# A change to a kernel

A Trainium2 kernel in raw Bass. Each change is traced through the code before it is run; then its result is given, and at the end why.

## The inputs

From the reference program:

~~~python
kernel_name = 'mk_macaron_d2_jaxref_r8_04b47e'
~~~

The reference program's inputs, by name, type and shape:

~~~text
L0_attn_x: float32 [8, 1024, 128]
L0_attn_W_in: float32 [128, 512]
L0_attn_conv_w: float32 [256, 1, 4]
L0_attn_W_x: float32 [256, 32]
L0_attn_W_dt: float32 [16, 256]
L0_attn_b_dt: float32 [256]
L0_attn_W_Bp: float32 [16, 256]
L0_attn_D_param: float32 [256]
L0_attn_W_out: float32 [256, 128]
L0_ffn_ln_w: float32 [128]
L0_ffn_Wg: float32 [128, 8]
L0_ffn_bg: float32 [8]
L0_ffn_W1a: float32 [8, 128, 512]
L0_ffn_b1a: float32 [8, 512]
L0_ffn_W1b: float32 [8, 128, 512]
L0_ffn_b1b: float32 [8, 512]
L0_ffn_W2: float32 [8, 512, 128]
L0_ffn_b2: float32 [8, 128]
L1_attn_in_proj_w: float32 [512, 128]
L1_attn_conv_w: float32 [256, 1, 4]
L1_attn_conv_b: float32 [256]
L1_attn_x_proj_w: float32 [192, 64]
L1_attn_dt_proj_w: float32 [256, 16]
L1_attn_dt_proj_b: float32 [256]
L1_attn_A_log: float32 [256, 16]
L1_attn_Dskip: float32 [256]
L1_attn_out_proj_w: float32 [128, 256]
L1_ffn_router_w: float32 [8, 128]
L1_ffn_w1: float32 [8, 128, 512]
L1_ffn_w2: float32 [8, 512, 128]
~~~

## The kernel

This version passes the check below. Parts that the changes do not touch are left out, as marked.

~~~python
import numpy as np
import concourse.bass as bass
from concourse import mybir
from contextlib import ExitStack, contextmanager
F32 = mybir.dt.float32
BF16 = mybir.dt.bfloat16
I32 = mybir.dt.int32
ALU = mybir.AluOpType
ACT = mybir.ActivationFunctionType
AX = mybir.AxisListType
P = 128
D = 128
SEQS = 8
SEQ = 1024
TOK = SEQS * SEQ
NT = TOK // P
E = 8
F = 512
FC = F // P
BLK = 256
NBLK = (2 * TOK + E * (BLK - 1)) // BLK
ROWS = NBLK * BLK
# ... lines 23 to 25 left out
RMS_EPS = float(np.finfo(np.float32).eps)
GRP = 4
EARLY = 3
NG = NT // GRP
# ... lines 30 to 36 left out
def two_slot_loop(eng, n, step):
    step(0, 0)
    step(1, 1)
    with eng.Fori(0, (n - 2) // 2) as i:
        step(i * 2 + 2, 0)
        step(i * 2 + 3, 1)
def slots_loop(eng, n, slots, step):
    for t in range(slots):
        step(t, t)
    with eng.Fori(1, n // slots) as i:
        for t in range(slots):
            step(i * slots + t, t)
def at(t, size=1):
    return slice(t * size, (t + 1) * size) if isinstance(t, int) else bass.ds(t * size, size)
# ... lines 51 to 54 left out
    def link(ins):
        count[0] += 1
        ins.then_inc(sem, 1)
        eng.wait_ge(sem, count[0])
    return link
@contextmanager
def layer_semaphores(nc):
    before = nc.snapshot_sems()
    yield
    nc.all_engine_barrier()
    nc.clear_and_free_semaphores(nc.allocated_since(before))
    nc.all_engine_barrier()
def load_and_constants(nc, c, x_dram):
    with ExitStack() as ctx:
        c.x_loaded = [nc.alloc_semaphore(f"x_loaded{q}") for q in range(NG // 2)]
        pool_step = nc.alloc_semaphore("const_pool_step")
# ... lines 71 to 77 stand in the diff
        beyond_i = ctx.enter_context(nc.sbuf_tensor("beyond_i", [P, ROWS // P], I32))
        block = ctx.enter_context(nc.Block())
        x_v = x_dram.rearrange("b s d -> (b s) d").rearrange("(j p) d -> p j d", p=P)
        @block.sync
        def _(sp):
            for q in range(NG // 2):
                sp.dma_start(c.x[:, at(q, 2 * GRP), :], x_v[:, at(q, 2 * GRP), :]).then_inc(c.x_loaded[q], 16)
        @block.gpsimd
        def _(pool):
            link = chain(pool, pool_step)
            link(nc.gpsimd.memset(c.ident[:, :], 0.0))
            link(nc.gpsimd.affine_select(out=c.ident[:, :], in_=c.ident[:, :], compare_op=ALU.not_equal,
                                         fill=1.0, base=0, pattern=[[-1, P]], channel_multiplier=1))
            link(nc.gpsimd.memset(c.earlier[:, :], 0.0))
            link(nc.gpsimd.affine_select(out=c.earlier[:, :], in_=c.earlier[:, :], compare_op=ALU.is_gt,
                                         fill=-1.0, base=0, pattern=[[1, P]], channel_multiplier=-1))
            link(nc.gpsimd.memset(c.ones_bf[:, :], 1.0))
            link(nc.gpsimd.memset(c.ones_f[:, :], 1.0))
            link(nc.gpsimd.memset(c.restart[:, :, :], 1.0))
# ... lines 97 to 103 stand in the diff
            link(nc.gpsimd.iota(beyond_i[:, :], pattern=[[P, ROWS // P]], base=2 * TOK, channel_multiplier=1))
        @block.vector
        def _(dve):
            dve.wait_ge(pool_step, 15)
            nc.vector.tensor_copy(c.expert_id[:, :, :], iota_i[:, :, :])
            nc.vector.tensor_copy(c.row_code[:, :], row_i[:, :])
            nc.vector.tensor_copy(c.block_row[:, :], blk_i[:, :])
            nc.vector.tensor_copy(c.low[:, :, :], low_i[:, :, :])
            nc.vector.tensor_copy(c.high[:, :, :], high_i[:, :, :])
            nc.vector.tensor_copy(c.tile_code[:, :, :, :], tile_i[:, :, :, :])
            nc.vector.tensor_copy(c.beyond[:, :], beyond_i[:, :])
def moe(nc, c, tag, gated, w, rows_before=False, by_token=False, cuts=(), add=0, pace=2, out=None):
    PACK = 3 * F + 2 * FC + D if gated else 2 * F
    W1A, W1B, B1A, B1B = 0, F, 2 * F, 2 * F + FC
    W2 = 2 * F + 2 * FC if gated else F
    B2 = W2 + F
    ends = tuple(cuts) + (NT,)
    S = len(ends)
    with ExitStack() as ctx:
        def sb(name, shape, dt=F32):
            return ctx.enter_context(nc.sbuf_tensor(f"{tag}_{name}", shape, dt))
# ... lines 125 to 127 left out
        gate_w = sb("gate_w", [D, E])
        weight, get_i = c.weight, c.get_i
        source = sb("source", [P, ROWS // P], I32)
        block_pack = sb("block_pack", [P, NBLK + 2], I32)
        w_loaded = sem("w_loaded")
        gate_loaded = sem("gate_loaded")
        if by_token:
            target = sb("target", [P, ROWS // P], I32)
        if gated:
            ln_w = sb("ln_w", [P, 1])
            gate_b = sb("gate_b", [P, E])
        packs_3d = packs[:, :, :]
        def loads(sp):
            for name, off, width in w["up"] + [(v, W2 + k * D, D) for k, v in enumerate(w["down"])]:
                sp.dma_start(packs_3d[:, :, off:off + width], name).then_inc(w_loaded, 16)
            if gated:
# ... lines 144 to 146 left out
                sp.dma_start(packs_3d[:, :, B2:B2 + D], w["b2"].rearrange("(a e) d -> a e d", a=1).to_broadcast([P, E, D])).then_inc(w_loaded, 16)
        DEEP = 8
        with ExitStack() as rc:
            def rsb(name, shape, dt=F32):
                return rc.enter_context(nc.sbuf_tensor(f"{tag}_{name}", shape, dt))
# ... lines 152 to 157 left out
            if not gated:
# ... lines 159 to 162 left out
            pos_i = rsb("pos_i", [P, 2, NT], I32)
            low_i = rsb("low_i", [P, 2, NT], I32)
            high_i = rsb("high_i", [P, 2, NT], I32)
            low = rsb("low", [P, NG, 2, GRP], BF16)
            high = rsb("high", [P, NG, 2, GRP], BF16)
# ... lines 168 to 171 left out
            xcT = rsb("xcT", [D, 2, GRP * P])
            L = rsb("L", [P, NT, E])
            oh = [rsb(f"oh{k}", [P, NT, E]) for k in range(2)]
            t8 = rsb("t8", [P, NT, E])
            u8 = rsb("u8", [P, NT, E])
            chosen = rsb("chosen", [P, NT, E], BF16)
            m = [rsb(f"m{k}", [P, NT]) for k in range(2)]
            place = rsb("place", [P, NT, E])
            shifted = [rsb(f"shifted{i}", [P, E, NT]) for i in range(2)] if S > 1 else None
            over = rsb("over", [P, E, NT])
            ind = rsb("ind", [P, NT])
            rank = rsb("rank", [P, NT])
            keep = rsb("keep", [P, NT])
            cum = rsb("cum", [P, E, NT])
            upto = rsb("upto", [P, S, E])
            upto_i = rsb("upto_i", [P, S, E], I32)
            size = rsb("size", [P, S, E])
# ... lines 189 to 197 stand in the diff
            tot_ps = rc.enter_context(nc.psum_tensor(f"{tag}_tot", [P, NT * E], F32))
            src_ps = rc.enter_context(nc.psum_tensor(f"{tag}_src", [P, 2, ROWS // P], F32))
            lps3 = lps[:, :].rearrange("p (t e) -> p t e", e=E)
            by_expert = [v[:, :].rearrange("p (e t) -> p e t", e=E) for v in (pre_ps, tot_ps)]
            def rsem(name):
                return nc.alloc_semaphore(f"{tag}_{name}")
            dve_step = rsem("route_dve_step")
            transposed = rsem("transposed")
            copied = rsem("copied")
            logits_done = rsem("logits_done")
            logits_shifted = rsem("logits_shifted")
            exp_done = rsem("exp_done")
            chosen_ready = rsem("chosen_ready")
            counted = rsem("counted")
            xs_ready = rsem("xs_ready")
            xs_stored = [rsem(f"xs_stored{u}") for u in range(DEEP)]
            stat_done, moments_done, spread_ready = rsem("stat_done"), rsem("moments_done"), rsem("spread_ready")
            root_ready, scale_step, scales_ready = rsem("root_ready"), rsem("scale_step"), rsem("scales_ready")
            self_added = rsem("self_added")
            rows_here = [rsem(f"rows_here{u}") for u in range(4)]
            rows_added = rsem("rows_added")
# ... lines 219 to 224 stand in the diff
            block = rc.enter_context(nc.Block())
            @block.vector
            def _(dve):
                link = chain(dve, dve_step)
                gain, guard = (1.0 + RMS_EPS, RMS_EPS * LN_EPS) if gated else (1.0, LN_EPS)
                def add_rows(g):
                    dve.wait_ge(rows_here[g % 4], (g // 4 + 1) * 32)
                    for k in range(2):
                        if k == 1:
                            dve.wait_ge(rows_added, g * 2 * GRP + GRP)
                        for j in range(GRP):
                            t = g * GRP + j
                            nc.vector.scalar_tensor_tensor(
                                out=c.x[:, at(t), :], in0=got[:, g % 4, k, j, :].unsqueeze(1), scalar=weight[k][:, at(t)],
# ... lines 239 to 252 left out
                    nc.vector.tensor_scalar(spread[:, cols], moments[:, cols, 1], gain, guard, ALU.mult, ALU.add).then_inc(spread_ready, 1)
                def scales(n):
                    cols = at(n, 2 * GRP)
                    dve.wait_ge(root_ready, n + 1)
                    nc.vector.reciprocal(rstd[:, cols], spread[:, cols]).then_inc(scale_step, 1)
                    dve.wait_ge(scale_step, n * 2 + 1)
                    nc.vector.scalar_tensor_tensor(out=shift[:, cols], in0=moments[:, cols, 0], scalar=-1.0, in1=rstd[:, cols],
                                                   op0=ALU.mult, op1=ALU.mult).then_inc(scales_ready, 1)
                    if not gated:
                        nc.vector.tensor_scalar(own_gain[:, cols], rstd[:, cols], 0.5, 1.0, ALU.mult, ALU.add).then_inc(scales_ready, 1)
# ... lines 263 to 307 stand in the diff
                    dve.wait_ge(exp_done, 1)
                    link(nc.vector.tensor_scalar(keep[:, :], rank[:, :], 1.0, None, ALU.add))
                    link(nc.vector.reciprocal(keep[:, :], keep[:, :]))
                    link(nc.vector.tensor_scalar(weight[0][:, :], keep[:, :], 0.5, None, ALU.mult))
                    link(nc.vector.tensor_tensor(weight[1][:, :], weight[0][:, :], rank[:, :], ALU.mult))
                else:
                    link(nc.vector.tensor_tensor(ind[:, :], m[0][:, :], m[1][:, :], ALU.add))
                    link(nc.vector.reciprocal(keep[:, :], ind[:, :]))
                    for k in range(2):
                        link(nc.vector.scalar_tensor_tensor(out=weight[k][:, :], in0=m[k][:, :], scalar=0.5,
                                                            in1=keep[:, :], op0=ALU.mult, op1=ALU.mult))
                dve.wait_ge(counted, 1)
                link(nc.vector.tensor_tensor_scan(cum[:, :, :].rearrange("p e t -> p (e t)"), c.restart[:, :, :].rearrange("p e t -> p (e t)"),
                                                  tot_ps[:, :], 0.0, ALU.mult, ALU.add))
                for i, end in enumerate(ends):
                    if gated:
                        link(nc.vector.tensor_scalar(upto_i[:, i, :], cum[:, :, end - 1], float(BLK - 1), None, ALU.add))
                    else:
                        link(nc.vector.tensor_scalar(upto_i[:, i, :], cum[:, :, end - 1], float(CAP), float(BLK - 1), ALU.min, ALU.add))
                link(nc.vector.tensor_tensor(cum[:, :, :], cum[:, :, :], by_expert[0], ALU.add))
                link(nc.vector.tensor_scalar(upto_i[:, :, :], upto_i[:, :, :], BLK.bit_length() - 1, BLK.bit_length() - 1,
# ... lines 329 to 331 left out
                if S > 1:
                    link(nc.vector.tensor_tensor(size[:, 1:S, :], upto[:, 1:S, :], upto[:, 0:S - 1, :], ALU.subtract))
                link(nc.vector.tensor_tensor_scan(run_end[:, :, :].rearrange("p i e -> p (i e)"), c.ones_f[:, 0:S * E],
                                                  size[:, :, :].rearrange("p i e -> p (i e)"), 0.0, ALU.mult, ALU.add))
                link(nc.vector.tensor_tensor(offset[:, :, :], run_end[:, :, :], upto[:, :, :], ALU.subtract))
                if S > 1:
                    link(nc.vector.tensor_tensor(further[:, 1:S, :], offset[:, 1:S, :], offset[:, 0:S - 1, :], ALU.subtract))
                def over_tiles(v):
                    return v.unsqueeze(2).to_broadcast([P, E, NT])
                if not gated:
                    link(nc.vector.tensor_scalar(over[:, :, :], cum[:, :, :], float(CAP), DROPPED, ALU.is_ge, ALU.mult))
                    link(nc.vector.tensor_tensor(cum[:, :, :], cum[:, :, :], over[:, :, :], ALU.add))
                for i in range(1, S):
                    link(nc.vector.tensor_tensor(over[:, :, :], cum[:, :, :], over_tiles(upto[:, i - 1, :]), ALU.is_ge))
# ... lines 346 to 348 left out
                if S > 1:
                    link(nc.vector.tensor_tensor(cum[:, :, :], cum[:, :, :], shifted[(S - 1) % 2][:, :, :], ALU.add))
                link(nc.vector.tensor_tensor(place[:, :, :], cum[:, :, :].rearrange("p e t -> p t e"),
                                             offset[:, 0, :].unsqueeze(1).to_broadcast([P, NT, E]), ALU.add))
                for k in range(2):
                    link(nc.vector.tensor_tensor(t8[:, :, :], oh[k][:, :, :], place[:, :, :], ALU.mult))
                    link(nc.vector.tensor_reduce(pos[:, k, :], t8[:, :, :], AX.X, ALU.add))
                link(nc.vector.tensor_copy(pos_i[:, :, :], pos[:, :, :]))
                if not by_token:
                    for k in range(2):
                        link(nc.vector.scalar_tensor_tensor(out=get_i[k][:, :], in0=pos[:, k, :], scalar=DROPPED,
                                                            in1=pos[:, k, :], op0=ALU.is_lt, op1=ALU.mult))
                link(nc.vector.tensor_scalar(high_i[:, :, :], pos_i[:, :, :], P.bit_length() - 1, None, ALU.logical_shift_right))
                link(nc.vector.tensor_scalar(low_i[:, :, :], pos_i[:, :, :], P - 1, None, ALU.bitwise_and))
                link(nc.vector.tensor_copy(high[:, :, :, :], high_i[:, :, :].rearrange("p k (g j) -> p g k j", j=GRP)))
                link(nc.vector.tensor_copy(low[:, :, :, :], low_i[:, :, :].rearrange("p k (g j) -> p g k j", j=GRP)))
                for g in range(NG):
                    wait(dve, marks_used, g - 1)
                    nc.vector.tensor_tensor(is_high[:, g % 2, :, :, :], c.high[:, :, :].unsqueeze(1).to_broadcast([P, GRP, ROWS // P, 2]),
                                            over_columns(high[:, g, :, :], ROWS // P), ALU.is_equal).then_inc(high_ready, 1)
                    nc.vector.tensor_tensor(is_low[:, g % 2, :, :, :], c.low[:, :, :].unsqueeze(1).to_broadcast([P, GRP, P, 2]),
                                            over_columns(low[:, g, :, :], P), ALU.is_equal).then_inc(low_ready, 1)
                    dve.wait_ge(high_ready, g + 1)
                    nc.vector.tensor_tensor(coded[:, g % 2, 0, :, :, :], is_high[:, g % 2, :, :, :],
                                            over_columns(c.tile_code[:, g, :, :], ROWS // P), ALU.mult).then_inc(tiles_coded, 1)
                if not gated:
# ... lines 375 to 388 stand in the diff
                link(nc.vector.tensor_tensor(value, value, src_ps[:, 1, :], ALU.add))
# ... lines 390 to 395 stand in the diff
                    link(nc.vector.tensor_tensor(target[:, :], code, padding, ALU.add))
            @block.tensor
            def _(pe):
                pe.wait_ge(gate_loaded, 48 if gated else 16)
                def turn(g):
                    pe.wait_ge(xs_ready, g * GRP + GRP)
                    wait(pe, copied, g - 1)
                    for k in range(GRP):
                        ins = nc.tensor.transpose(tps[g % 2][:, at(k, P)], xs[:, g % DEEP, k, :], c.ident[:, :])
                    ins.then_inc(transposed, 1)
                def logits(g):
                    pe.wait_ge(copied, g + 1)
                    for k in range(GRP):
                        ins = nc.tensor.matmul(lps[:, at(g * GRP + k, E)], xcT[:, g % 2, at(k, P)], gate_w[:, :],
                                               start=True, stop=True)
                    ins.then_inc(logits_done, 1)
                turn(0)
                for g in range(NG):
                    if g + 1 < NG:
                        turn(g + 1)
                    logits(g)
                pe.wait_ge(chosen_ready, 1)
                ch = chosen[:, :, :].rearrange("p t e -> p e t")
                nc.tensor.matmul(by_expert[0], c.earlier[:, :], ch, start=True, stop=True)
                nc.tensor.matmul(by_expert[1], c.ones_bf[:, :], ch, start=True, stop=True).then_inc(counted, 1)
                for g in range(NG):
                    pe.wait_ge(low_ready, g + 1)
                    pe.wait_ge(tiles_coded, g + 1)
                    pe.wait_ge(rows_coded, g + 1)
                    for j in range(2 * GRP):
# ... lines 426 to 431 stand in the diff
                    act.wait_ge(spread_ready, n + 1)
                    cols = at(n, 2 * GRP)
                    nc.scalar.activation(spread[:, cols], spread[:, cols], ACT.Sqrt).then_inc(root_ready, 1)
                def normalise(g):
                    act.wait_ge(scales_ready, (g // 2 + 1) * (1 if gated else 3))
                    wait(act, transposed, g - DEEP + 1)
                    wait(act, xs_stored[g % DEEP], g // DEEP * 16)
                    for j in range(GRP):
                        t = g * GRP + j
                        nc.scalar.activation(xs[:, g % DEEP, j:j + 1, :], c.x[:, at(t), :], ACT.Identity,
                                             scale=rstd[:, at(t)], bias=shift[:, at(t)]).then_inc(xs_ready, 1)
                def copy_out(g):
                    act.wait_ge(transposed, g + 1)
                    wait(act, logits_done, g - 1)
                    if gated:
# ... lines 447 to 465 stand in the diff
                                         scale=c.row_code[:, 0:1]).then_inc(rows_coded, 1)
            @block.gpsimd
            def _(pool):
                if not gated:
                    for t in range(NT):
                        pool.wait_ge(scales_ready, (t // (2 * GRP) + 1) * 3)
                        pool.wait_ge(xs_ready, t + 1)
                        nc.gpsimd.tensor_scalar(c.x[:, at(t), :], c.x[:, at(t), :], own_gain[:, at(t)], own_shift[:, at(t)],
                                                ALU.mult, ALU.add).then_inc(self_added, 1)
            @block.sync
            def _(sp):
# ... lines 477 to 484 left out
                def gate_loads():
                    sp.dma_start(gate_w[:, :], w["gate"], allow_slow_non_contiguous=True).then_inc(gate_loaded, 16)
                    if gated:
                        sp.dma_start(ln_w[:, :], w["ln_w"].rearrange("(d a) -> d a", a=1), allow_slow_non_contiguous=True).then_inc(gate_loaded, 16)
                        sp.dma_start(gate_b[:, :], w["gate_b"].rearrange("(a d) -> a d", a=1).to_broadcast([P, E])).then_inc(gate_loaded, 16)
                gate_loads()
                for g in range(NG):
                    if rows_before:
# ... lines 493 to 495 left out
                        if g + 3 < NG:
# ... lines 497 to 499 left out
                for u in range(DEEP):
                    sp.wait_ge(xs_stored[u], NG // DEEP * 16)
        with ExitStack() as rc:
            def rsb(name, shape, dt=F32):
                return rc.enter_context(nc.sbuf_tensor(f"{tag}_{name}", shape, dt))
            def bank(name):
                return rc.enter_context(nc.psum_tensor(f"{tag}_{name}", [P, 2, BLK], F32))
            def rsem(name):
                return nc.alloc_semaphore(f"{tag}_{name}")
            AHEAD = 4
            rows = rsb("rows", [P, AHEAD, 2, D])
            rowsT = rsb("rowsT", [D, 2, BLK])
            own = rsb("own", [P, 2, W2 + F])
            own_b2 = rsb("own_b2", [P, 2, D]) if gated else None
            bias_ready = rsem("bias_ready")
            act_a = rsb("act_a", [P, 2, 2, BLK])
            hid = rsb("hid", [P, 2, FC, BLK])
# ... lines 517 to 520 left out
            B_ps = [bank(f"B_ps{h}") for h in range(2)] if gated else None
            Y_ps = [rc.enter_context(nc.psum_tensor(f"{tag}_Y_ps{u}", [P, 2, D], F32)) for u in range(2)]
            rows_loaded = [rsem(f"rows_loaded{u}") for u in range(AHEAD)]
            rows_used = rsem("rows_used")
            rowsT_ready = rsem("rowsT_ready")
            up_ready = rsem("up_ready")
            down_ready = rsem("down_ready")
            a_ready = rsem("a_ready")
            b_ready = rsem("b_ready")
            silu_ready = rsem("silu_ready")
            hid_ready = rsem("hid_ready")
            y_ready = rsem("y_ready")
            y_copied = rsem("y_copied")
            y_stored = [rsem(f"y_stored{u}") for u in range(AHEAD)]
            block = rc.enter_context(nc.Block())
# ... lines 536 to 539 left out
            full_at = [min((2 * P * end + E * (BLK - 1)) // BLK, NBLK) for end in ends]
            turn_of, turns = {b: [] for b in range(NBLK)}, 0
            for b in range(NBLK):
                for _ in range(pace):
                    part = next((i for i, end in enumerate(ends) if turns < 2 * end))
                    if turns < 2 * add and b >= full_at[part] + LEAD:
# ... lines 546 to 548 left out
            if add:
                mine = rsb("mine", [P, RINGS, 2, D])
                mine_here = [rsem(f"mine_here{u}") for u in range(RINGS)]
                mine_added, x_stored = rsem("mine_added"), rsem("x_stored")
                o_v = None if out is None else out.rearrange("b s d -> (b s) d").rearrange("(t p) d -> p t d", p=P)
            def get_row(pool, t, k):
                part = next(i for i, end in enumerate(ends) if t < end)
                if k == 0 and (t == 0 or t in ends):
                    for u in range(AHEAD):
                        pool.wait_ge(y_stored[u], rounds(full_at[part], u) * 16)
                wait(pool, mine_added, (t - RINGS) * 2 + k + 1)
                pool.indirect_dma_start(mine[:, t % RINGS, k, :], None, c.rows_out[0:full_at[part] * BLK, :],
                                        bass.IndirectOffsetOnAxis(get_i[k][:, t:t + 1], 0)).then_inc(mine_here[t % RINGS], 16)
            def add_row(dve, t, k):
# ... lines 563 to 565 left out
                nc.vector.scalar_tensor_tensor(
                    out=c.x[:, at(t), :], in0=mine[:, t % RINGS, k, :].unsqueeze(1), scalar=weight[k][:, at(t)],
# ... lines 568 to 573 left out
            def all_blocks(eng, step):
                for b in range(AHEAD + 2):
                    step(b, b % 2, b % AHEAD, b // AHEAD, first=(b == 0))
                with eng.Fori(0, (NBLK - 3) // AHEAD - 1) as i:
                    for j in range(AHEAD + 2, 2 * AHEAD + 2):
                        step(i * AHEAD + j, j % 2, j % AHEAD, i + j // AHEAD)
                step(NBLK - 1, 0, (NBLK - 1) % AHEAD, (NBLK - 1) // AHEAD, last=True)
# ... lines 581 to 584 left out
            assert (NBLK - 3) % AHEAD == 0
            @block.gpsimd
            def _(pool):
# ... lines 588 to 600 left out
                for b in range(NBLK):
# ... lines 602 to 608 left out
                if by_token:
                    for b in range(NBLK - LAG, NBLK):
                        scatter(b)
                    for u in range(AHEAD):
                        pool.wait_ge(y_stored[u], rounds(NBLK, u) * 32)
            @block.tensor
            def _(pe):
                def turn(b, u, used):
                    pe.wait_ge(rows_loaded[u], used * 32 + 32)
                    wait(pe, rowsT_ready, b)
                    for r in range(2):
                        ins = nc.tensor.transpose(T_ps[:, r, 0:P], rows[:, u, r, :], c.ident[:, :])
                    ins.then_inc(rows_used, 1)
                def up(b, slot, h):
# ... lines 623 to 627 left out
                    if gated:
# ... lines 629 to 643 left out
                def step(b, slot, u, used, first=False, last=False):
# ... lines 645 to 654 left out
                all_blocks(pe, step)
                down(NBLK - 1, 0)
            @block.scalar
            def _(act):
                def turned(b, slot):
                    act.wait_ge(rows_used, b + 1)
                    wait(act, a_ready if not gated else b_ready, b * 2 - 2)
                    turned_rows = rowsT[:, slot, :].rearrange("p (r q) -> p r q", r=2)
                    if gated:
# ... lines 664 to 666 left out
                def silu(b, slot, h):
                    act.wait_ge(a_ready, b * 2 + h + 1)
                    if gated:
# ... lines 670 to 678 left out
                def step(b, slot, last=False):
# ... lines 680 to 685 left out
                step(0, 0)
                step(1, 1)
                with act.Fori(0, (NBLK - 3) // 2) as i:
                    step(i * 2 + 2, 0)
                    step(i * 2 + 3, 1)
                step(NBLK - 1, 0, last=True)
            @block.vector
            def _(dve):
                def expert_of(b):
                    return dve.value_load(block_pack[0:1, at(b)], min_val=0, max_val=E - 1)
                def select_up(b, slot, e):
                    wait(dve, b_ready if gated else a_ready, b * 2 - 2)
                    if gated:
# ... lines 699 to 717 left out
                def finish(b, slot, u, used):
                    dve.wait_ge(y_ready, b + 1)
                    wait(dve, y_stored[u], used * (32 if by_token else 16))
                    if gated:
                        dve.wait_ge(bias_ready, b + 1)
                        nc.vector.tensor_tensor(y_sb[:, u, :, :], Y_ps[slot][:, :, :],
                                                own_b2[:, slot, :].unsqueeze(1).to_broadcast([P, 2, D]),
# ... lines 725 to 727 left out
                def step(b, slot, u, used, first=False, last=False):
# ... lines 729 to 731 left out
                    if gated:
# ... lines 733 to 735 left out
                    if gated:
                        mul(b, slot, 1)
                    if not last:
                        select_down(b + 1, 1 - slot, e)
                        if gated:
# ... lines 741 to 745 left out
                if gated:
                    select_bias(0, 0, e0)
                if not add:
                    all_blocks(dve, step)
                else:
                    for b in range(NBLK):
                        step(b, b % 2, b % AHEAD, b // AHEAD, first=(b == 0), last=(b == NBLK - 1))
                        for t, k in turn_of[b - LAG_ADD] if b >= LAG_ADD else ():
                            add_row(dve, t, k)
                finish(NBLK - 1, 0, (NBLK - 1) % AHEAD, (NBLK - 1) // AHEAD)
                for b in range(NBLK - LAG_ADD, NBLK):
# ... lines 757 to 761 left out
            def _(sp):
# ... lines 763 to 765 left out
                if not by_token:
                    if out is None:
                        all_blocks(sp, store)
                    else:
                        sent = 0
                        for b in range(NBLK):
# ... lines 772 to 776 left out
                        for g in range(sent, NG):
                            send_x(sp, g)
                        sp.wait_ge(x_stored, NG * 16)
                    for u in range(AHEAD):
                        sp.wait_ge(y_stored[u], rounds(NBLK, u) * 16)
def gated_scan(nc, c, tag, w):
# ... lines 783 to 789 left out
    with ExitStack() as ctx:
        def sb(name, shape, dt=F32):
            return ctx.enter_context(nc.sbuf_tensor(f"{tag}_{name}", shape, dt))
# ... lines 793 to 821 left out
        banks = [ctx.enter_context(nc.psum_tensor(f"{tag}_bank{i}", [P, 512], F32)) for i in range(BANKS)]
# ... lines 823 to 857 left out
        block = ctx.enter_context(nc.Block())
        @block.sync
        def _(sp):
# ... lines 861 to 863 left out
            load(tap_rows[:, :, :], w["taps"].rearrange("(a k) i -> a k i", a=1).to_broadcast([P, CONV, INNER]))
# ... lines 865 to 907 left out
        def _(pe):
# ... lines 909 to 944 left out
            def turn_rows(t):
                for g in range(2):
# ... lines 947 to 949 left out
                    for k in range(GRP):
                        ins = nc.tensor.transpose(use.ps[:, at(k, P)], xn[:, g * GRP + k, :], c.ident[:, :])
# ... lines 952 to 961 left out
            def project_wide(t, part):
                for cc in range(HC):
                    Use("low", t, cc).taken(pe)
                for k in range(part * HALVES * HC, (part + 1) * HALVES * HC):
# ... lines 966 to 984 left out
        def _(act):
            act.wait_ge(loaded, LOADS)
            act.wait_ge(cleared, 5)
            def keep_of(s):
                for k in (HALVES * HC - 2, HALVES * HC - 1):
                    Use("wide", s, k).taken(act)
                nc.scalar.activation(keep[:, :, :], keep[:, :, :], ACT.Exp).then_inc(exp_ready, 1)
# ... lines 992 to 1073 left out
        def _(dve):
# ... lines 1075 to 1095 left out
            def convolve(t):
                for i, m in enumerate(ON_DVE):
# ... lines 1098 to 1101 left out
                    for step in range(CONV - 1):
                        k = CONV - 2 - step
                        wait(dve, conv_step, done + step)
# ... lines 1105 to 1107 left out
            def scan(s):
# ... lines 1109 to 1111 left out
                nc.vector.tensor_scalar(keep[:, :, :], keep[:, :, :], 0.0, float(np.float32(1) - np.float32(1e-4)),
# ... lines 1113 to 1159 left out
def selective_scan(nc, c, tag, w):
# ... lines 1161 to 1167 left out
    with ExitStack() as ctx:
        def sb(name, shape, dt=F32):
            return ctx.enter_context(nc.sbuf_tensor(f"{tag}_{name}", shape, dt))
        def sem(name):
            return nc.alloc_semaphore(f"{tag}_{name}")
        def ps(name, width):
            return ctx.enter_context(nc.psum_tensor(f"{tag}_{name}", [P, width], F32))
# ... lines 1175 to 1187 left out
        index = sb("index", [P, 2, TILES], I32)
# ... lines 1189 to 1250 left out
        def windows(step, slot, step_last=False):
            for s in range(-1, SEQS + 1):
                for i in range(ALLN):
                    if 0 <= s < SEQS and not step_last:
                        step(s * ALLN + i)
                    slot(s, s + 1 if s + 1 < SEQS else None, i)
                    if 0 <= s < SEQS and step_last:
                        step(s * ALLN + i)
# ... lines 1259 to 1261 left out
        block = ctx.enter_context(nc.Block())
        @block.sync
        def _(sp):
# ... lines 1265 to 1269 left out
            load(taps, w["taps"].rearrange("(a k) i -> a k i", a=1).to_broadcast([P, CONV, INNER]))
# ... lines 1271 to 1280 left out
            def load_B(q):
# ... lines 1282 to 1285 left out
                sp.dma_start(B_row[q % RING][:, :],
                             bc_rows[q // ALLN % 2, h, 0, :, n, :].unsqueeze(0).to_broadcast([P // 2, 2, SEQ])
                             ).then_inc(B_loaded[q % RING], 16)
            def load_C(q):
# ... lines 1290 to 1293 left out
                sp.dma_start(C_row[q % RING][:, :],
                             bc_rows[q // ALLN % 2, h, 1, :, n, :].unsqueeze(0).to_broadcast([P // 2, 2, SEQ])
                             ).then_inc(C_loaded[q % RING], 16)
            def step(q):
# ... lines 1298 to 1317 left out
            windows(step, slot)
        @block.gpsimd
        def _(pool):
# ... lines 1321 to 1341 left out
            def soften(t, h, i):
                done = t * 4 * HALVES + 4 * h
                if i == 0:
                    pool.wait_ge(soft_act, t * 8 + 4 * h + 4)
                    nc.gpsimd.tensor_tensor(e[:, h, :], e[:, h, :], e1[:, h, :], ALU.subtract).then_inc(soft_pool, 1)
# ... lines 1347 to 1367 left out
            def step(q):
# ... lines 1369 to 1387 left out
            windows(step, slot)
        @block.tensor
        def _(pe):
            def reduce(q):
# ... lines 1392 to 1395 left out
                for cc in range(HC):
                    ins = nc.tensor.matmul(y_ps[:, at(cc, 512)], c.ident[:, :], prod[q % 2][:, at(cc, 512)],
# ... lines 1398 to 1403 left out
            def project_out(s, g, part):
                use = Use("out", s, g)
                if part == 0:
                    pe.wait_ge(y_gated, s * HALVES + HALVES)
                    use.fill(pe)
                for j in range(2 * part, 2 * part + 2):
# ... lines 1410 to 1412 left out
                if part == 1:
# ... lines 1414 to 1419 left out
            def turn_rows(t, g):
# ... lines 1421 to 1423 left out
                for k in range(GRP):
                    ins = nc.tensor.transpose(use.ps[:, at(k, P)], xn[:, g * GRP + k, :], c.ident[:, :])
                ins.then_inc(use.full, 1)
            def convolve(t, k, part):
                use = Use("conv", t, k)
                m, cc = k // HC, k % HC
                if part == 0:
# ... lines 1431 to 1433 left out
                for tap in range(2 * part, 2 * part + 2):
                    ins = nc.tensor.matmul(use.ps[:, :], w_conv[:, tap, at(m, P)], xnT[:, cc * 512 + tap:cc * 512 + tap + 512],
                                           start=(tap == 0), stop=(tap == CONV - 1))
                if part == 1:
# ... lines 1438 to 1454 left out
            def slot(s, t, i):
                if s >= 1 and 1 <= i < 3:
                    for part in range(2):
                        project_out(s - 1, i - 1, part)
# ... lines 1459 to 1480 left out
        def _(act):
            def decay_of(q):
# ... lines 1483 to 1487 left out
                nc.scalar.activation(dA[q % 2][:, :], delta[s % 2][:, h, :], ACT.Exp,
# ... lines 1489 to 1547 left out
            def exponent(t, h):
                act.wait_ge(abs_done, t * 4 + h * 2 + 2)
                nc.scalar.activation(e[:, h, :], e[:, h, :], ACT.Exp, scale=-1.0).then_inc(soft_act, 1)
# ... lines 1551 to 1559 left out
            def step(q):
# ... lines 1561 to 1600 left out
            nc.scalar.activation(decay[:, :, :], decay[:, :, :], ACT.Exp).then_inc(decay_ready, 1)
# ... lines 1602 to 1604 left out
            windows(step, slot)
        @block.vector
        def _(dve):
# ... lines 1608 to 1641 left out
            def step(q):
# ... lines 1643 to 1674 left out
            for h in range(HALVES):
                nc.vector.tensor_scalar(skip[:, h, :], c.ident[:, :], d_skip[:, h:h + 1], None, ALU.mult).then_inc(skip_ready, 1)
            windows(step, slot)
def program(nc, a, out, stages=range(6)):
    with ExitStack() as ctx:
        def sb(name, shape, dt=F32):
            return ctx.enter_context(nc.sbuf_tensor(name, shape, dt))
        c = Core()
        c.x = sb("x_res", [P, NT, D])
        c.ident = sb("ident", [P, P])
        c.earlier = sb("earlier", [P, P], BF16)
        c.ones_bf = sb("ones_bf", [P, P], BF16)
        c.ones_f = sb("ones_f", [P, NT])
        c.restart = sb("restart", [P, E, NT])
        c.weight = [sb(f"weight{k}", [P, NT]) for k in range(2)]
# ... lines 1690 to 1696 stand in the diff
        c.beyond = sb("beyond", [P, ROWS // P])
        c.rows_in = nc.dram_tensor("rows_in", [TOK, D], F32, kind="Internal").ap()
        c.rows_out = nc.dram_tensor("rows_out", [ROWS, D], F32, kind="Internal").ap()
        c.rows_by_token = nc.dram_tensor("rows_by_token", [2 * TOK, D], F32, kind="Internal").ap()
        c.rows_by_choice = [c.rows_by_token[at(k, TOK), :] for k in range(2)]
        load_and_constants(nc, c, a["L0_attn_x"])
        def moe0(tag):
            w = {"gate": a["L0_ffn_Wg"], "gate_b": a["L0_ffn_bg"], "ln_w": a["L0_ffn_ln_w"],
                 "up": [(a["L0_ffn_W1a"].rearrange("e d f -> d e f"), 0, F),
                        (a["L0_ffn_W1b"].rearrange("e d f -> d e f"), F, F)],
# ... lines 1707 to 1760 left out
~~~

## The check

Each version is built for the chip and then run in the instruction-level simulator with its race detector on. The run must end, and the outputs must be finite and agree with the reference within bounds. A version can fail by a data race, a semaphore race, a deadlock, NaN or inf, wrong values, a read of memory that it has not written, or a refusal by the build. The simulator fills memory that was never written with NaN and refuses most reads of bytes that still belong to an earlier tile.

## Change 1, to the kernel above

~~~diff
--- before.py
+++ after.py
@@ -71,7 +71,7 @@
         dve_step = nc.alloc_semaphore("const_dve_step")
         iota_i = ctx.enter_context(nc.sbuf_tensor("iota_i", [P, NT, E], I32))
         row_i = ctx.enter_context(nc.sbuf_tensor("row_i", [P, 1], I32))
-        blk_i = ctx.enter_context(nc.sbuf_tensor("blk_i", [P, NBLK + 2], I32))
+        blk_i = ctx.enter_context(nc.sbuf_tensor("blk_i", [P, 1], I32))
         low_i = ctx.enter_context(nc.sbuf_tensor("low_i", [P, P, 2], I32))
         high_i = ctx.enter_context(nc.sbuf_tensor("high_i", [P, ROWS // P, 2], I32))
         tile_i = ctx.enter_context(nc.sbuf_tensor("tile_i", [P, NG, 2, GRP], I32))
@@ -97,7 +97,7 @@
             link(nc.gpsimd.memset(c.restart[:, :, 0:1], 0.0))
             link(nc.gpsimd.iota(iota_i[:, :, :], pattern=[[0, NT], [1, E]], base=0, channel_multiplier=0))
             link(nc.gpsimd.iota(row_i[:, :], pattern=[[0, 1]], base=1, channel_multiplier=1))
-            link(nc.gpsimd.iota(blk_i[:, :], pattern=[[BLK, NBLK + 2]], base=0, channel_multiplier=0))
+            link(nc.gpsimd.iota(blk_i[:, :], pattern=[[0, 1]], base=0, channel_multiplier=BLK))
             link(nc.gpsimd.iota(low_i[:, :, :], pattern=[[1, P], [0, 2]], base=0, channel_multiplier=0))
             link(nc.gpsimd.iota(high_i[:, :, :], pattern=[[1, ROWS // P], [0, 2]], base=0, channel_multiplier=0))
             link(nc.gpsimd.iota(tile_i[:, :, :, :], pattern=[[GRP, NG], [NT, 2], [1, GRP]], base=0, channel_multiplier=0))
@@ -189,9 +189,10 @@
             run_end = rsb("run_end", [P, S, E])
             offset = rsb("offset", [P, S, E])
             further = rsb("further", [P, S, E])
-            bmap = rsb("bmap", [P, NBLK + 2])
-            passed = rsb("passed", [P, NBLK + 2, S * E])
-            round_done = rsb("round_done", [P, NBLK + 2])
+            passed = rsb("passed", [P, S * E])
+            bmap = rsb("bmap", [P, 1])
+            bmap_i = rsb("bmap_i", [P, 1], I32)
+            spread_map = rsb("spread_map", [P, P], BF16)
             tps = [rc.enter_context(nc.psum_tensor(f"{tag}_tps{u}", [P, GRP * P], F32)) for u in range(2)]
             lps = rc.enter_context(nc.psum_tensor(f"{tag}_lps", [P, NT * E], F32))
             pre_ps = rc.enter_context(nc.psum_tensor(f"{tag}_pre", [P, NT * E], F32))
@@ -219,6 +220,7 @@
             high_ready, low_ready, rows_coded = rsem("high_ready"), rsem("low_ready"), rsem("rows_coded")
             tiles_coded = rsem("tiles_coded")
             marks_used = rsem("marks_used")
+            map_ready, map_spread = rsem("map_ready"), rsem("map_spread")
             x_v = c.rows_in.rearrange("(t p) d -> p t d", p=P)
             def over_columns(v, n):
                 return v.rearrange("p k (j r) -> p (k j) r", r=2).unsqueeze(2).to_broadcast([P, GRP, n, 2])
@@ -263,45 +265,56 @@
                         nc.vector.scalar_tensor_tensor(out=own_shift[:, cols], in0=moments[:, cols, 0], scalar=-0.5, in1=rstd[:, cols],
                                                        op0=ALU.mult, op1=ALU.mult).then_inc(scales_ready, 1)
                     dve.sem_inc(scale_step, 1)
+                def over_experts(v):
+                    return v.unsqueeze(2).to_broadcast([P, NT // 2, E])
+                def softmax(part, step):
+                    ts = at(part, NT // 2)
+                    if step == 0:
+                        dve.wait_ge(logits_done, (part + 1) * NG // 2)
+                        link(nc.vector.tensor_copy(L[:, ts, :], lps3[:, ts, :]))
+                        link(nc.vector.tensor_reduce(m[0][:, ts], L[:, ts, :], AX.X, ALU.max))
+                        nc.vector.tensor_tensor(t8[:, ts, :], L[:, ts, :], over_experts(m[0][:, ts]), ALU.subtract).then_inc(logits_shifted, 1)
+                    else:
+                        dve.wait_ge(exp_done, part + 1)
+                        link(nc.vector.tensor_reduce(ind[:, ts], u8[:, ts, :], AX.X, ALU.add))
+                        link(nc.vector.reciprocal(rank[:, ts], ind[:, ts]))
+                        link(nc.vector.tensor_tensor(L[:, ts, :], u8[:, ts, :], over_experts(rank[:, ts]), ALU.mult))
+                def best_two(part):
+                    ts = at(part, NT // 2)
+                    for k in range(2):
+                        link(nc.vector.tensor_reduce(m[k][:, ts], L[:, ts, :], AX.X, ALU.max))
+                        link(nc.vector.tensor_tensor(t8[:, ts, :], L[:, ts, :], over_experts(m[k][:, ts]), ALU.is_lt))
+                        link(nc.vector.scalar_tensor_tensor(out=t8[:, ts, :], in0=t8[:, ts, :], scalar=float(E),
+                                                            in1=c.expert_id[:, ts, :], op0=ALU.mult, op1=ALU.add))
+                        link(nc.vector.tensor_reduce(ind[:, ts], t8[:, ts, :], AX.X, ALU.min))
+                        link(nc.vector.tensor_tensor(oh[k][:, ts, :], c.expert_id[:, ts, :], over_experts(ind[:, ts]), ALU.is_equal))
+                        if k == 0:
+                            link(nc.vector.scalar_tensor_tensor(out=L[:, ts, :], in0=oh[0][:, ts, :], scalar=-3e38,
+                                                                in1=L[:, ts, :], op0=ALU.mult, op1=ALU.add))
                 for g in range(NG):
                     if rows_before:
                         add_rows(g)
                     if g % 2 == 0 and g > 0:
                         scales(g // 2 - 1)
+                    if g == NG - 2 and not gated:
+                        softmax(0, 0)
                     statistics(g)
                     if g % 2 == 1:
                         spreads(g // 2)
                 scales(NG // 2 - 1)
                 dve.wait_ge(gate_loaded, 48 if gated else 16)
+                for part in range(2):
+                    if gated:
+                        dve.wait_ge(logits_done, (part + 1) * NG // 2)
+                        link(nc.vector.tensor_tensor(L[:, at(part, NT // 2), :], lps3[:, at(part, NT // 2), :],
+                                                     gate_b[:, :].unsqueeze(1).to_broadcast([P, NT // 2, E]), ALU.add))
+                    else:
+                        if part == 1:
+                            softmax(1, 0)
+                        softmax(part, 1)
+                    best_two(part)
                 if not gated:
                     dve.wait_ge(self_added, NT)
-                dve.wait_ge(logits_done, NG)
-                if gated:
-                    link(nc.vector.tensor_tensor(L[:, :, :], lps3,
-                                                 gate_b[:, :].unsqueeze(1).to_broadcast([P, NT, E]), ALU.add))
-                else:
-                    link(nc.vector.tensor_copy(L[:, :, :], lps3))
-                    link(nc.vector.tensor_reduce(m[0][:, :], L[:, :, :], AX.X, ALU.max))
-                    nc.vector.tensor_tensor(t8[:, :, :], L[:, :, :],
-                                            m[0][:, :].unsqueeze(2).to_broadcast([P, NT, E]),
-                                            ALU.subtract).then_inc(logits_shifted, 1)
-                    dve.wait_ge(exp_done, 1)
-                    link(nc.vector.tensor_reduce(ind[:, :], u8[:, :, :], AX.X, ALU.add))
-                    link(nc.vector.reciprocal(rank[:, :], ind[:, :]))
-                    link(nc.vector.tensor_tensor(L[:, :, :], u8[:, :, :],
-                                                 rank[:, :].unsqueeze(2).to_broadcast([P, NT, E]), ALU.mult))
-                for k in range(2):
-                    bc = m[k][:, :].unsqueeze(2).to_broadcast([P, NT, E])
-                    link(nc.vector.tensor_reduce(m[k][:, :], L[:, :, :], AX.X, ALU.max))
-                    link(nc.vector.tensor_tensor(t8[:, :, :], L[:, :, :], bc, ALU.is_lt))
-                    link(nc.vector.scalar_tensor_tensor(out=t8[:, :, :], in0=t8[:, :, :], scalar=float(E),
-                                                        in1=c.expert_id[:, :, :], op0=ALU.mult, op1=ALU.add))
-                    link(nc.vector.tensor_reduce(ind[:, :], t8[:, :, :], AX.X, ALU.min))
-                    link(nc.vector.tensor_tensor(oh[k][:, :, :], c.expert_id[:, :, :],
-                                                 ind[:, :].unsqueeze(2).to_broadcast([P, NT, E]), ALU.is_equal))
-                    if k == 0:
-                        link(nc.vector.scalar_tensor_tensor(out=L[:, :, :], in0=oh[0][:, :, :], scalar=-3e38,
-                                                            in1=L[:, :, :], op0=ALU.mult, op1=ALU.add))
                 nc.vector.tensor_tensor(chosen[:, :, :], oh[0][:, :, :], oh[1][:, :, :], ALU.add).then_inc(chosen_ready, 1)
                 if gated:
                     nc.vector.tensor_tensor(ind[:, :], m[1][:, :], m[0][:, :], ALU.subtract).then_inc(logits_shifted, 1)
@@ -375,14 +388,12 @@
                     for k in range(2):
                         link(nc.vector.tensor_scalar(keep[:, :], pos[:, k, :], DROPPED, None, ALU.is_lt))
                         link(nc.vector.tensor_tensor(weight[k][:, :], weight[k][:, :], keep[:, :], ALU.mult))
-                link(nc.vector.tensor_tensor(passed[:, :, :], c.block_row[:, :].unsqueeze(2).to_broadcast([P, NBLK + 2, S * E]),
-                                             run_end[:, :, :].rearrange("p i e -> p (i e)").unsqueeze(1).to_broadcast([P, NBLK + 2, S * E]),
-                                             ALU.is_ge))
-                link(nc.vector.tensor_reduce(bmap[:, :], passed[:, :, :], AX.X, ALU.add))
-                for i in range(1, S):
-                    link(nc.vector.tensor_scalar(round_done[:, :], bmap[:, :], float(E), float(-E), ALU.is_ge, ALU.mult))
-                    link(nc.vector.tensor_tensor(bmap[:, :], bmap[:, :], round_done[:, :], ALU.add))
-                link(nc.vector.tensor_scalar(block_pack[:, :], bmap[:, :], float(E - 1), None, ALU.min))
+                link(nc.vector.tensor_scalar(passed[:, :], run_end[:, :, :].rearrange("p i e -> p (i e)"), c.block_row[:, 0:1], None, ALU.is_le))
+                link(nc.vector.tensor_reduce(bmap[:, :], passed[:, :], AX.X, ALU.add))
+                link(nc.vector.tensor_copy(bmap_i[:, :], bmap[:, :]))
+                link(nc.vector.tensor_scalar(bmap_i[:, :], bmap_i[:, :], E - 1, None, ALU.bitwise_and))
+                link(nc.vector.tensor_copy(bmap[:, :], bmap_i[:, :]))
+                nc.vector.tensor_scalar(spread_map[:, :], c.ident[:, :], bmap[:, 0:1], None, ALU.mult).then_inc(map_ready, 1)
                 dve.wait_ge(marks_used, NG)
                 value, code, second, padding = (found[:, i, :] for i in range(4))
                 link(nc.vector.tensor_scalar(value, src_ps[:, 0, :], float(P), None, ALU.mult))
@@ -390,6 +401,8 @@
                 link(nc.vector.tensor_scalar(code, value, -1.0, 0.0, ALU.add, ALU.max))
                 link(nc.vector.tensor_scalar(second, code, float(TOK), float(-TOK), ALU.is_ge, ALU.mult))
                 link(nc.vector.tensor_tensor(source[:, :], code, second, ALU.add))
+                dve.wait_ge(map_spread, 1)
+                link(nc.vector.tensor_copy(block_pack[:, :], tot_ps[:, 0:NBLK + 2]))
                 if by_token:
                     link(nc.vector.scalar_tensor_tensor(out=padding, in0=value, scalar=0.0, in1=c.beyond[:, :],
                                                         op0=ALU.is_equal, op1=ALU.mult))
@@ -426,6 +439,8 @@
                         ins = nc.tensor.matmul(src_ps[:, :, :], is_low[:, g % 2, j // 2, :, j % 2], coded[:, g % 2, :, j // 2, :, j % 2],
                                                start=(g == 0 and j == 0), stop=(g == NG - 1 and j == 2 * GRP - 1))
                     ins.then_inc(marks_used, 1)
+                pe.wait_ge(map_ready, 1)
+                nc.tensor.matmul(tot_ps[:, 0:P], c.ones_bf[:, :], spread_map[:, :], start=True, stop=True).then_inc(map_spread, 1)
             @block.scalar
             def _(act):
                 def root(n):
@@ -447,19 +462,24 @@
                         nc.scalar.activation(xcT[:, g % 2, :], tps[g % 2][:, :], ACT.Copy, scale=ln_w[:, 0:1]).then_inc(copied, 1)
                     else:
                         nc.scalar.copy(xcT[:, g % 2, :], tps[g % 2][:, :]).then_inc(copied, 1)
+                def exponentials(part):
+                    act.wait_ge(logits_shifted, part + 1)
+                    nc.scalar.activation(u8[:, at(part, NT // 2), :], t8[:, at(part, NT // 2), :], ACT.Exp).then_inc(exp_done, 1)
                 act.wait_ge(gate_loaded, 48 if gated else 16)
                 for g in range(NG):
                     if g % 2 == 0:
                         root(g // 2)
+                    if g == NG - 2 and not gated:
+                        exponentials(0)
                     normalise(g)
                     if g > 0:
                         copy_out(g - 1)
                 copy_out(NG - 1)
-                act.wait_ge(logits_shifted, 1)
                 if gated:
+                    act.wait_ge(logits_shifted, 1)
                     nc.scalar.activation(rank[:, :], ind[:, :], ACT.Exp).then_inc(exp_done, 1)
                 else:
-                    nc.scalar.activation(u8[:, :, :], t8[:, :, :], ACT.Exp).then_inc(exp_done, 1)
+                    exponentials(1)
                 for g in range(NG):
                     act.wait_ge(high_ready, g + 1)
                     nc.scalar.activation(coded[:, g % 2, 1, :, :, :], is_high[:, g % 2, :, :, :], ACT.Copy,
@@ -1690,7 +1710,7 @@
         c.get_i = [sb(f"get{k}", [P, NT], I32) for k in range(2)]
         c.expert_id = sb("expert_id", [P, NT, E])
         c.row_code = sb("row_code", [P, 1])
-        c.block_row = sb("block_row", [P, NBLK + 2])
+        c.block_row = sb("block_row", [P, 1])
         c.low = sb("low", [P, P, 2], BF16)
         c.high = sb("high", [P, ROWS // P, 2], BF16)
         c.tile_code = sb("tile_code", [P, NG, 2, GRP], BF16)
~~~

### Trace

1. Hunks in order.
   - `blk_i` shrinks to [P, 1]; its iota becomes partition-wise, 256 per partition.
   - `passed`, `bmap` shrink; `bmap_i`, `spread_map` are new; `round_done` goes.
   - New semaphores `map_ready`, `map_spread`.
   - DVE: `softmax(part, step)` and `best_two(part)` work on halves of 32 tiles, with part 0's first step placed at g == 14 when not gated. The wait `logits_done >= NG` becomes `(part + 1) * NG // 2`. The `self_added` wait moves down.
   - DVE block map becomes per partition, spread by a PE matmul into `tot_ps[:, 0:P]`, then copied to `block_pack`.
   - PE adds that matmul; ACT adds `exponentials(part)`.
   - `c.block_row` shrinks to [P, 1].

2. Constants. TOK = 8192, NT = 64, NG = 16, NBLK = 18424 // 256 = 71, ROWS // P = 142, NBLK + 2 = 73. The 73 block indices fit in 128 partitions and inside the 128 matmul columns.

3. Is `blk_i` fully written and its sum still counted? `pattern=[[0, 1]]` with `channel_multiplier=BLK` gives 256·p, up to 32512, exact in F32. The number of linked Pool instructions is unchanged, so `pool_step` 15 keeps its meaning. The full-shape copy fills `c.block_row[:, :]`.

4. Does the new map compute the old expert? `is_le` of `run_end` against `c.block_row[:, 0:1]` is block_row >= run_end with the operands swapped. The reduce yields one count per partition. Masking with 7 takes the old rounds off: counts 0 to 8S-1 give the same expert. Only count 8S differs, giving 0 where the old code gave 7. That happens for blocks starting at or after the last run's end, which hold padding only, and 0 is a legal `value_load` value. The values agree where they matter.

5. Does the spread deliver the values? `spread_map[p, q]` is ident times bmap[p], with 0 to 7 exact in BF16. `c.ones_bf` as stationary sums over p, so every output row holds bmap[q]. `tot_ps[:, 0:73]` is then copied into I32 `block_pack`. DVE writes the multiply with `then_inc(map_ready, 1)`, PE waits for 1, and DVE waits `map_spread` 1. The old contents of `tot_ps` were read by the linked scan well before `map_ready`. The matmul sets start, so it overwrites.

6. Can the map waits form a cycle? DVE raises `map_ready` before waiting `marks_used >= 16`. PE waits for `map_ready` after its 16 mark groups, which depend on earlier DVE and ACT work. DVE then waits `map_spread`. No cycle.

7. Can the early softmax hang? At g = 14 DVE has done `scales(6)`, which needs `root(6)`, issued by ACT at g = 12. `softmax(0, 0)` waits `logits_done >= 8`, thus logits(7), needing turn(8) and copy_out(7). ACT does normalise(8), which turn(8) needs, and copy_out(7) by g = 8 and proceeds as far as `root(7)` at g = 14, where it waits `spread_ready` 8. DVE gives that after statistics(15). ACT then runs `exponentials(0)`, which needs `logits_shifted` 1, already issued. `scales(7)` gets `root_ready` 8. Later, `softmax(0, 1)` waits `exp_done` 1, `softmax(1, 0)` waits 16 groups, and `exponentials(1)` follows copy_out(15). The last trip closes as well.

8. Do the halves overwrite one another? The unlinked subtract into `t8` writes its half and raises `logits_shifted`; ACT reads that half before `exp_done`. `best_two(part)` rewrites `t8` and `m[0]` only in the same half after `exp_done >= part + 1`, which follows the subtract. `L`, `ind`, `rank`, `oh` use the same slice, with links between dependent instructions. Gated code raises `logits_shifted` once and takes `exp_done` 1 as before. `self_added` still precedes `chosen`, and nothing between reads `c.x`. The SBUF side is ordered.

9. What did the removed `dve.wait_ge(logits_done, NG)` protect besides the logits bytes? `lps` is [P, NT * E] F32: 512 · 4 = 2048 bytes, one whole PSUM bank. PE writes `lps[:, at(g * GRP + k, E)]` for all 16 groups into it. With the old wait no matmul into the bank remained when DVE read it. Now DVE reads columns 0..255 after `logits_done >= 8`, while groups 8..15 write columns 256..511 of the same bank, on all four quadrants.

10. Does another wait hold PE off during the read? In PE's loop `turn(g+1)` waits `xs_ready` and `copied`, and `logits(g)` waits `copied >= g + 1`. None looks at a DVE read of `lps`. Non-gated: at DVE's g = 14, `scales(6)` has just released normalise(12) and (13) through `scales_ready`, so ACT can copy and PE can run logits(11), logits(12) while DVE issues `tensor_copy(L[:, ts, :], lps3[:, ts, :])`. Gated: after `scales(7)` DVE waits only for 8, already met, and adds `gate_b` from `lps3` as ACT is only then released to normalise groups 14 and 15, whose logits PE has yet to write. So the bank is under DVE read with matmuls into it unordered.

11. Are disjoint columns sufficient? The Trainium skill page on PSUM says a TensorE write and a VectorE read on one bank and quadrant collide even at disjoint columns, that the hardware does not arbitrate, and that readers mostly get wrong data. The guard must be by bank. The bytes are distinct, but the bank is not. The second half's wait of 16 is sound; the first half's wait of 8 is not.

12. Other banks: `tot_ps` is also a full 2 KiB tensor, and its last matmul is ordered against its DVE readers on both sides. PSUM is not enlarged.

13. Weighing. The map rewrite, the waits and the values hold. The remaining fault is the half-way read of the `lps` bank, met in the first routing phase, gated or not, with no wait between PE's later logits matmuls and DVE's read. The check counts a bank conflict as a data race, so that is the expected first failure. The doubt is whether the detector flags disjoint columns in one bank.

Verdict before the run: it fails with a data race (chance of passing: 34 in 100).

### Result

The version failed with a data race.

~~~text
PsumBankConflict: PSUM bank conflict (core 0): DVE READ(m0_lps) and the earlier PE WRITE(m0_lps) both use PSUM bank 2, partitions 0-31, and nothing orders them: the earlier instruction is PE instruction #108 and engine DVE is only synchronized with PE instructions through #96.
Prior Instruction I-694 :  PE Matmult out=[dt.float32@m0_lps_set+408:[[512, 128], [1, 8]]] in=[dt.float32@m0_gate_w_set:[[8, 128], [1, 8]], dt.float32@m0_xcT_set+384:[[1024, 128], [1, 128]]] start_tensor_calc=True stop_tensor_calc=True tile_size=(128, 128) tile_position=(0, 0)  update:S[m0_logits_done]++1
Current Instruction I-341 : DVE TensorTensor wait:S[m0_logits_done]>=8 out=[dt.float32@m0_L_set:[[512, 128], [1, 256]]] in=[dt.float32@m0_lps_set:[[512, 128], [1, 256]], dt.float32@m0_gate_b_set:[[8, 128], [0, 32], [1, 8]]] op=AluOpType.add  update:S[m0_route_dve_step]++1
~~~

## Trying a fix

Steps 9 to 11 found this: in `m0`, the gated `gate_b` add reads `lps` columns 0..255 in bank 2 after `logits_done>=8`, while PE #108 writes column 408, tile 51, beyond #96. Each half needs its own bank, which keeps the early read.

~~~diff
--- before.py
+++ after.py
@@ -195,9 +195,9 @@
             spread_map = rsb("spread_map", [P, P], BF16)
             tps = [rc.enter_context(nc.psum_tensor(f"{tag}_tps{u}", [P, GRP * P], F32)) for u in range(2)]
-            lps = rc.enter_context(nc.psum_tensor(f"{tag}_lps", [P, NT * E], F32))
+            lps = [rc.enter_context(nc.psum_tensor(f"{tag}_lps{u}", [P, NT * E], F32)) for u in range(2)]
             pre_ps = rc.enter_context(nc.psum_tensor(f"{tag}_pre", [P, NT * E], F32))
             tot_ps = rc.enter_context(nc.psum_tensor(f"{tag}_tot", [P, NT * E], F32))
             src_ps = rc.enter_context(nc.psum_tensor(f"{tag}_src", [P, 2, ROWS // P], F32))
-            lps3 = lps[:, :].rearrange("p (t e) -> p t e", e=E)
+            lps3 = [v[:, :].rearrange("p (t e) -> p t e", e=E) for v in lps]
             by_expert = [v[:, :].rearrange("p (e t) -> p e t", e=E) for v in (pre_ps, tot_ps)]
             def rsem(name):
@@ -272,5 +272,5 @@
                     if step == 0:
                         dve.wait_ge(logits_done, (part + 1) * NG // 2)
-                        link(nc.vector.tensor_copy(L[:, ts, :], lps3[:, ts, :]))
+                        link(nc.vector.tensor_copy(L[:, ts, :], lps3[part][:, ts, :]))
                         link(nc.vector.tensor_reduce(m[0][:, ts], L[:, ts, :], AX.X, ALU.max))
                         nc.vector.tensor_tensor(t8[:, ts, :], L[:, ts, :], over_experts(m[0][:, ts]), ALU.subtract).then_inc(logits_shifted, 1)
@@ -307,5 +307,5 @@
                     if gated:
                         dve.wait_ge(logits_done, (part + 1) * NG // 2)
-                        link(nc.vector.tensor_tensor(L[:, at(part, NT // 2), :], lps3[:, at(part, NT // 2), :],
+                        link(nc.vector.tensor_tensor(L[:, at(part, NT // 2), :], lps3[part][:, at(part, NT // 2), :],
                                                      gate_b[:, :].unsqueeze(1).to_broadcast([P, NT // 2, E]), ALU.add))
                     else:
@@ -420,5 +420,5 @@
                     pe.wait_ge(copied, g + 1)
                     for k in range(GRP):
-                        ins = nc.tensor.matmul(lps[:, at(g * GRP + k, E)], xcT[:, g % 2, at(k, P)], gate_w[:, :],
+                        ins = nc.tensor.matmul(lps[g // (NG // 2)][:, at(g * GRP + k, E)], xcT[:, g % 2, at(k, P)], gate_w[:, :],
                                                start=True, stop=True)
                     ins.then_inc(logits_done, 1)
~~~

Groups 0..7 write one full-bank tensor and groups 8..15 the other, so the waits for 8 and 16 each cover every write to the bank that DVE then reads. The printed routing tensors rise from six banks to seven of eight. The risks are a use of `lps` in a left-out line and a second fault behind the first; the traced waits and map arithmetic make both unlikely. Chance of passing: 88 in 100.

The patched version passed the check.

The run confirms that two tensors, one per half of the logits, end the bank conflict and that the map and softmax hunks pass with it; no hunk was tested alone, and the patched version was not run on a chip. The patch cures the fault with no added wait and keeps the half-way read. It gives up one more PSUM bank, and half of each `lps` tensor stays unused.

## Why change 1 failed

The rule is the Trainium skill's PSUM page: a TensorE write and a VectorE read in one bank and quadrant collide even at disjoint columns. Before the change, `dve.wait_ge(logits_done, NG)` kept every logits matmul before the read; the half-way wait orders only the writes of the columns that are read. A chip is harmed too whenever they overlap (not run).

The trace in hindsight. Steps 9 to 11 decided it and hold. Step 10's gated branch is the reported instruction, and its `logits(12)`, though named for the ungated branch, is the reported writer. Step 13's doubt "whether the detector flags disjoint columns in one bank" is settled: it does. The patched version keeps the block-map spread, softmax halves and semaphores of steps 3 to 8, and it passed. The body of `wait` is not printed, so the order that passes through it rests on its likely meaning.

To carry over. When a wait for all PE groups is cut to the groups whose columns are read, check whether later groups still write the same 2 KiB PSUM bank and quadrant with nothing else ordering those writes against the read; disjoint columns do not separate them.
